# A change to a kernel

A Trainium2 kernel in raw Bass. Each change is traced through the code before it is run; then its result is given, and at the end why.

## The inputs

From the reference program:

~~~python
kernel_name = 'mk_perceiver_d1_seqx_r4_e4efa0'
~~~

The reference program's inputs, by name, type and shape:

~~~text
x: float32 [8, 64, 256]
ctx_1024: float32 [8, 1024, 256]
L0_xattn_Wq: float32 [256, 1024]
L0_xattn_Wkv: float32 [256, 2048]
L0_xattn_Wo: float32 [1024, 256]
L0_xattn_ln1_w: float32 [256]
L0_xattn_ln1_b: float32 [256]
L0_xattn_ln2_w: float32 [256]
L0_xattn_ln2_b: float32 [256]
L0_attn_norm_w: float32 [256]
L0_attn_norm_b: float32 [256]
L0_attn_W_in: float32 [256, 1024]
L0_attn_conv_w: float32 [512, 4]
L0_attn_conv_b: float32 [512]
L0_attn_x_proj_w: float32 [512, 33]
L0_attn_dt_w: float32 [512]
L0_attn_dt_b: float32 [512]
L0_attn_A_log: float32 [512, 16]
L0_attn_D: float32 [512]
L0_attn_W_out: float32 [512, 256]
L0_ffn_combine_weights: float32 [2048, 8]
L0_ffn_top_idx: int32 [512, 8]
L0_ffn_W1: float32 [8, 256, 1024]
L0_ffn_b1: float32 [8, 1024]
L0_ffn_W2: float32 [8, 1024, 256]
L0_ffn_b2: float32 [8, 256]
~~~

## The kernel

This version passes the check below. Parts that the changes do not touch are left out, as marked.

~~~python
from contextlib import ExitStack
import concourse.bass as bass
from concourse import mybir
F32 = mybir.dt.float32
F32R = mybir.dt.float32r
BF16 = mybir.dt.bfloat16
I32 = mybir.dt.int32
ALU = mybir.AluOpType
ACT = mybir.ActivationFunctionType
X = mybir.AxisListType.X
XY = mybir.AxisListType.XY
ds = bass.ds
P = 128
EPS = 1e-5
def perceiver_kernel(nc, x, ctx_in, Wq, Wkv, Wo, ln1_w, ln1_b, ln2_w, ln2_b,
                     norm_w, norm_b, W_in, conv_w, conv_b, x_proj_w, dt_w, dt_b, A_log, D_skip, W_out,
                     combine_w, top_idx, W1, b1, W2, b2, out):
    B, L, C = x.shape
    S = ctx_in.shape[1]
    INNER = Wq.shape[1]
    DH = 64
    HP = INNER // (2 * DH)
    CK = C // P
    SJ = S // P
    T = B * L
    TT = T // P
    BP = P // L
    DI = conv_w.shape[0]
    DT = DI // P
    TAPS = conv_w.shape[1]
    NS = A_log.shape[1]
    NX = x_proj_w.shape[1]
    E, _, FF = W1.shape
    FT = FF // P
    SC = top_idx.shape[0] // P
    RING = 4
    EG = E // RING
    ROUNDS = T // P
    SCALE = float(DH) ** -0.5
    GT = 4
    MISC = 8
    assert HP == MISC and C == 2 * P and P == 2 * L and SJ == 8 and TT * P == T == 512
    top = ExitStack()
    with top:
        def sem(name):
            return top.enter_context(nc.semaphore(name))
        def sb(stack, name, shape, dt=F32):
            return stack.enter_context(nc.sbuf_tensor(name, shape, dt))
        def row(v):
            return v.rearrange("(a d) -> a d", a=1)
# ... lines 51 to 53 left out
        psum = top.enter_context(nc.psum_tensor("psum", [P, 8, 512], F32))
# ... lines 55 to 109 left out
        def part(*shape):
            size = 1
            for n in shape:
                size *= n
            view = room[:, used[0]:used[0] + size]
            used[0] += size
            return view.rearrange("p (a b) -> p a b", b=shape[-1])
        win = part(CK, 2 * DI)
        wout = part(DT, C)
        NR = 64 + NX
# ... lines 120 to 140 left out
        before = sb(mam, "before", [P, P], BF16)
# ... lines 142 to 206 left out
        TWO = psum[:, 0:2, :]
        CUT = 364
        LG_A, LG_B = psum[:, 0:2, 0:CUT], psum[:, 2, 0:S + L - 2 * CUT]
        TP, PV, OC, MB = [psum[:, 3, :], psum[:, 4, :]], psum[:, 5, 0:C], psum[:, 6, :], psum[:, 7, :]
        XB = (0, 1, 3, 6)
        GB = (0, 6)
# ... lines 213 to 241 left out
        def count(b, hp):
            return HP * b + hp + 1
        def back(b, slot, hp, n):
            if hp >= n:
                return b, slot, hp - n
            if isinstance(b, int) and b == 0:
                return None
            return b - 1, 1 - slot, hp - n + HP
        def apart(eng):
            eng.sem_inc(s_apart, 1)
        def misc_count(b, m):
            return MISC * b + m + 1
        def misc_dst(slot, m, hi):
            if m < 4:
                k, a = m // 2, m % 2
                return (qk_hi if hi else qk_lo)[slot][:, k, a * HP // 2:(a + 1) * HP // 2]\
                    .rearrange("p h a l -> p (h a l)")
            h, k = m % 4 // 2, m % 2
            return (kvt_hi if hi else kvt_lo)[slot][:, k, h * 512:(h + 1) * 512]
        first_groups = list(zip(list(range(4, MISC)) + list(range(4)), (7, 2, 0, 1, 3, 4, 5, 6)))
        def half(slot):
            return slice(slot * L, (slot + 1) * L)
        def all_steps(loops, body, drain):
            body(0, 0, True, None)
            with loops.Fori(0, B // 2 - 1) as p:
                body(2 * p + 1, 1, True, None)
                body(2 * p + 2, 0, True, p)
            body(B - 1, 1, False, None)
            drain(B, 0, B // 2 - 1)
        def further_rounds(eng, do_round):
            eng.wait_ge(r_pos, 2)
            longest = eng.value_load(most_i[0:1, 0:1], min_val=0, max_val=T)
            with eng.If(longest > P):
                with eng.Fori(1, ROUNDS) as r:
                    do_round(r)
# ... lines 277 to 314 left out
            def load_expert(e, i):
                sp.dma_start(w1[i][:], W1[ds(e, 1)].rearrange("a (k p) n -> p (a k) n", p=P)).then_inc(ld_e[i], 16)
                sp.dma_start(w2[i][:], W2[ds(e, 1)].rearrange("a (k p) n -> p (a k) n", p=P)).then_inc(ld_e[i], 16)
# ... lines 318 to 333 left out
            def more_loads(r):
                for e in range(E):
                    sp.wait_ge(f_o, E * r + e - RING + 1)
                    load_expert(e, e % RING)
# ... lines 338 to 345 left out
            def link(ins):
                done[0] += 1
                ins.then_inc(s_pool, 1)
                pool.wait_ge(s_pool, done[0])
# ... lines 350 to 359 left out
            def queries(b):
                pool.wait_ge(s_misc, MISC * (b - 1) + 4)
                apart(pool)
                pool.wait_ge(s_lcur, 3 * b)
                apart(pool)
                for h in range(2):
                    rows = slice(h * DH, (h + 1) * DH)
                    pool.tensor_copy(q_cur[rows, :, h, :], q_t[rows, :, ds(b * L, L)]).then_inc(s_qcur, 1)
                    pool.wait_ge(s_qcur, 2 * b + h + 1)
            def latents(b, slot):
                rows = half(slot)
                flat = x_lat[:].rearrange("p t c -> p (t c)")
                pool.wait_ge(s_klo, b + 1)
                apart(pool)
                pool.tensor_copy(lat_cur[rows], flat[rows, ds((b - slot) * (C // BP), C)]).then_inc(s_lcur, 1)
                pool.wait_ge(s_lcur, 3 * b + 1)
                apart(pool)
                pool.tensor_scalar(cur_hi[rows], lat_cur[rows], 1.0, 0.0, ALU.mult, ALU.add).then_inc(s_lcur, 1)
                pool.wait_ge(s_lcur, 3 * b + 2)
                pool.tensor_tensor(cur_lo[rows], lat_cur[rows], cur_hi[rows].bitcast(F32), ALU.subtract)\
                    .then_inc(s_lcur, 1)
# ... lines 381 to 412 left out
            def body(b, slot, more, pair):
                if more:
                    queries(b + 1)
                    context(b + 1, 1 - slot)
                    latents(b + 1, 1 - slot)
                    pool.wait_ge(s_lcur, 3 * (b + 2))
# ... lines 419 to 462 left out
            def link(ins):
                done[0] += 1
                ins.then_inc(s_dve, 1)
                dve.wait_ge(s_dve, done[0])
            def stats(src, st, mv, j_n):
                for j in range(j_n):
                    last = dve.bn_stats(st[:, j, :], src[:, j, :])
                link(last)
                for j in range(j_n):
                    last = dve.bn_aggr(mv[:, j, :], st[:, j, :])
                return last
            def ctx_stats(b, part):
                if part == 0:
                    dve.wait_ge(ld_ctx, 16 * (b + 1))
                for j in range(part * SJ // 2, (part + 1) * SJ // 2):
                    last = dve.bn_stats(cstat[:, j, :], ctx_nat[:, j, :])
                if part == 1:
                    last.then_inc(s_cst, 1)
                    dve.wait_ge(s_cst, b + 1)
                    apart(dve)
                    for j in range(SJ):
                        last = dve.bn_aggr(cmv[:, j, :], cstat[:, j, :])
                    last.then_inc(s_cmv, 1)
            def misc_lo(b, slot, m, turn=None, where=MB):
                dve.wait_ge(s_mhi, misc_count(b, m if turn is None else turn))
                dve.tensor_tensor(misc_dst(slot, m, False), where,
                                  misc_dst(slot, m, True).bitcast(F32), ALU.subtract).then_inc(s_mlo, 1)
            def ctx_scale(b):
                dve.wait_ge(s_csh, b + 1)
                for j in range(SJ):
                    last = dve.tensor_scalar(ctx_nat[:, j, :], ctx_nat[:, j, :], crstd[:, j:j + 1],
                                             cshift[:, j:j + 1], ALU.mult, ALU.add)
                last.then_inc(s_cz, 1)
# ... lines 496 to 513 left out
            def tail_lo(part, now):
                b, slot, hp = now
                u = hp % 2
                high, low, where, t0, t1 = {"A": (s_hA, s_lA, TP[0], 0, 4), "B": (s_hB, s_lB, TP[1], 4, 8),
                                            "C": (s_hC, s_lC, TP[0], 8, 9)}[part]
                dve.wait_ge(high, count(b, hp))
                rows = slice(0, P) if part != "C" else half(slot)
                dve.tensor_tensor(pt_lo[u][rows, t0:t1, :],
                                  where[rows, 0:(t1 - t0) * P].rearrange("p (t m) -> p t m", m=P),
                                  pt_hi[u][rows, t0:t1, :].bitcast(F32), ALU.subtract).then_inc(low, 1)
# ... lines 524 to 557 left out
            def body(b, slot, more, pair):
                for hp in range(HP):
                    step(b, slot, hp, True, more, pair)
            def drain(b, slot, pair):
                step(b, slot, 0, False, False, pair)
                for hp in (1, 2, 3):
                    p3 = back(b, slot, hp, 3)
                    if p3[0] is not b:
                        dve.wait_ge(s_yt, count(p3[0], p3[2]))
                        dve.tensor_copy(y_t[:], OC[:, 0:C].rearrange("p (k m) -> p k m", k=CK)).then_inc(s_yte, 1)
                    if hp == 3:
                        dve.wait_ge(s_wo, pair + 1)
                        dve.tensor_tensor(x1[:, ds(pair, 1), :], x1[:, ds(pair, 1), :], MB[:, 0:C].unsqueeze(1),
                                          ALU.add).then_inc(s_woe, 1)
# ... lines 572 to 614 left out
            def picks(r):
                if not isinstance(r, int):
                    dve.wait_ge(f_cs, r)
                    dve.wait_ge(f_gat, EG * CK * r)
                    apart(dve)
                    dve.tensor_scalar(slot_of[:], slot_of[:], -float(P), None, ALU.add).then_inc(f_shift, 1)
                    dve.wait_ge(f_shift, r)
                    apart(dve)
                dve.tensor_tensor(pick[:].rearrange("p t e s -> p (t e) s"),
                                  iota_f[:].unsqueeze(1).to_broadcast((P, TT * E, P)),
                                  slot_of[:].rearrange("p t e -> p (t e)").unsqueeze(2).to_broadcast((P, TT * E, P)),
                                  ALU.is_equal).then_inc(f_pick, 1)
# ... lines 627 to 666 left out
                dve.tensor_tensor(read[i][:], state[i][:], psum[:, 5 + i:6 + i, :].to_broadcast((P, DT, T)),
                                  ALU.mult).then_inc(m_rd, 1)
            dve.wait_ge(m_zs, 1)
            for d in range(DT):
                dve.wait_ge(m_acc, NS + d)
                link(dve.scalar_tensor_tensor(out=conv[:, d, :], in0=xc[:, d, :], scalar=dvec[:, 3, d:d + 1],
                                              in1=psum[:, d, :], op0=ALU.mult, op1=ALU.add))
                dve.tensor_tensor(conv[:, d, :], conv[:, d, :], zs[:, d, :], ALU.mult).then_inc(m_y, 1)
            dve.wait_ge(m_x1m, 1)
            for t in range(TT):
                dve.wait_ge(m_yo, t + 1)
                dve.tensor_tensor(x1[:, t, :], x1[:, t, :], psum[:, 4 + t, 0:C], ALU.add).then_inc(m_out, 1)
            for t in range(TT):
                dve.wait_ge(m_out, t + 1)
                dve.bn_stats(fstat[:, t, :], x1[:, t, :]).then_inc(f_bn, 1)
            for t in range(TT):
                dve.wait_ge(f_bn, t + 1)
                last = dve.bn_aggr(fmv[:, t, :], fstat[:, t, :])
            last.then_inc(f_stat, 1)
            dve.wait_ge(f_rs, 1)
            for t in range(TT):
                last = dve.tensor_scalar(f_nat[:, t, :], x1[:, t, :], fmv[:, t, 0:1], frstd[:, t:t + 1],
                                         ALU.subtract, ALU.mult)
                last.then_inc(f_ln, 1)
            for t in range(TT):
                dve.wait_ge(f_hi_done, t + 1)
                dve.tensor_tensor(f_lo[:, t, :], f_nat[:, t, :], f_hi[:, t, :].bitcast(F32), ALU.subtract)\
                    .then_inc(f_lo_done, 1)
            def expert_round(r):
                dve.wait_ge(f_cs, r + 1)
                apart(dve)
                dve.tensor_reduce(coef_slot[:], psum[:, 4, 0:2 * E].rearrange("p (e h) -> p e h", h=2), X, ALU.add)\
                    .then_inc(f_cse, 1)
                dve.wait_ge(f_cse, r + 1)
                apart(dve)
                with dve.Fori(0, EG) as q:
                    for i in range(RING):
                        e = E * r + RING * q + i
                        dve.wait_ge(f_o, e + 1)
                        dve.tensor_scalar(o_s[:], psum[:, 4 + i % 2, 0:C], coef_slot[:, ds(RING * q + i, 1)], None,
                                          ALU.mult).then_inc(f_os, 1)
                        dve.wait_ge(f_oh, e + 1)
                        dve.tensor_tensor(o_lo[:], o_s[:], o_hi[:].bitcast(F32), ALU.subtract).then_inc(f_ol, 1)
                    dve.wait_ge(f_sc, EG * r + q + 1)
                    for k in range(CK):
                        dve.tensor_tensor(acc_t[:, k, :], acc_t[:, k, :], psum[:, 6 + k, :], ALU.add)\
                            .then_inc(f_sce, 1)
                    dve.wait_ge(f_sce, CK * (EG * r + q + 2))
            dve.wait_ge(f_b2e, CK)
            dve.sem_inc(f_sce, CK)
            expert_round(0)
            def next_round(r):
                picks(r)
                expert_round(r)
            further_rounds(dve, next_round)
            dve.sem_inc(f_all, ROUNDS)
            for t in range(TT):
                dve.wait_ge(f_fin, t + 1)
                dve.tensor_tensor(res_nat[:, t, :], x1[:, t, :], psum[:, t, 0:C], ALU.add).then_inc(f_done, 1)
        @block.scalar
        def _(act):
            for g in range(HP // 2):
                act.wait_ge(s_pwk, g + 1)
                act.activation(wk_t[:, 2 * g:2 * g + 2, :], TP[g % 2].rearrange("p (a c) -> p a c", c=C), ACT.Copy)\
                    .then_inc(s_pwke, 1)
            act.wait_ge(s_platt, 1)
            act.activation(latt[:], TWO, ACT.Copy).then_inc(s_pevac, 1)
            act.activation(latt_hi[:], TWO, ACT.Copy).then_inc(s_pevac, 1)
            for t in range(HP):
                act.wait_ge(s_pq, t + 1)
                act.activation(q_t[:, t, :], psum[:, 5 + t % 2, :], ACT.Copy).then_inc(s_pqe, 1)
            act.wait_ge(s_pqe, HP)
            act.wait_ge(s_id, 1)
            for h in range(2):
                rows = slice(h * DH, (h + 1) * DH)
                act.activation(q_cur[rows, :, h, :], q_t[rows, :, 0:L], ACT.Copy).then_inc(s_qcur, 1)
            def misc_hi(b, slot, m, turn=None, where=MB):
                act.wait_ge(s_misc, misc_count(b, m if turn is None else turn))
                act.activation(misc_dst(slot, m, True), where, ACT.Copy).then_inc(s_mhi, 1)
            def own_rows(b, slot):
                for src, dst in ((latt_hi, kvt_hi), (latt_lo, kvt_lo)):
                    act.activation(dst[slot][:, :, S:], src[:, :, ds(b * L, L)].bitcast(F32), ACT.Copy)\
                        .then_inc(s_own, 1)
            for n, (m, bank) in enumerate(first_groups):
                misc_hi(0, 0, m, n, psum[:, bank, :])
            act.wait_ge(s_pevac, 2)
            act.wait_ge(s_plo, 1)
            own_rows(0, 0)
            def tail_hi(part, now):
                b, slot, hp = now
                u = hp % 2
                turned, high, where, t0, t1 = {"A": (s_tA, s_hA, TP[0], 0, 4), "B": (s_tB, s_hB, TP[1], 4, 8),
                                               "C": (s_tC, s_hC, TP[0], 8, 9)}[part]
                act.wait_ge(turned, count(b, hp))
                rows = slice(0, P) if part != "C" else half(slot)
                act.activation(pt_hi[u][rows, t0:t1, :],
                               where[rows, 0:(t1 - t0) * P].rearrange("p (t m) -> p t m", m=P), ACT.Copy)\
                    .then_inc(high, 1)
            def mean_value(now):
                b, slot, hp = now
                act.wait_ge(s_pv, count(b, hp))
                act.wait_ge(s_rd, count(b, hp))
                before = back(b, slot, hp, 1)
                if before:
                    act.wait_ge(s_yt, count(before[0], before[2]))
                act.activation(y_n[:], PV, ACT.Copy, scale=rden[slot][:, hp:hp + 1]).then_inc(s_y, 1)
            def keep_out(now, pair):
                b, slot, hp = now
                act.wait_ge(s_o, count(b, hp))
                if slot == 0 and pair is not None:
                    act.wait_ge(s_wo, pair + 1)
                act.activation(o_t[:, hp, slot * L:(slot + 1) * L], OC[:, C:C + L], ACT.Copy).then_inc(s_oe, 1)
            def step(b, slot, hp, live, more, pair):
                p1, p2, p3 = (back(b, slot, hp, n) for n in (1, 2, 3))
                if p3:
                    mean_value(p3)
                if p1:
                    if p3:
                        act.wait_ge(s_pv, count(p3[0], p3[2]))
                    tail_hi("A", p1)
                    tail_hi("B", p1)
                if live:
                    act.wait_ge(s_nb, count(b, hp))
                    if p2:
                        act.wait_ge(s_tC, count(p2[0], p2[2]))
                    act.activation(prob[hp % 2][:, 0:2 * CUT].rearrange("p (a n) -> p a n", n=CUT), LG_A, ACT.Exp,
                                   bias=nbias[slot][:, hp:hp + 1], scale=SCALE,
                                   accum_out=den_part[slot][:, hp, 0:1])
                    act.activation(prob[hp % 2][:, 2 * CUT:], LG_B, ACT.Exp, bias=nbias[slot][:, hp:hp + 1],
                                   scale=SCALE, accum_out=den_part[slot][:, hp, 1:2]).then_inc(s_exp, 1)
                if p1:
                    tail_hi("C", p1)
                if p3:
                    keep_out(p3, pair if hp >= 3 else None)
                if more:
                    misc_hi(b + 1, 1 - slot, hp)
                    if hp == MISC - 1:
                        own_rows(b + 1, 1 - slot)
            def body(b, slot, more, pair):
                for hp in range(HP):
                    step(b, slot, hp, True, more, pair)
            def drain(b, slot, pair):
                step(b, slot, 0, False, False, None)
                for hp in (1, 2):
                    p3 = back(b, slot, hp, 3)
                    mean_value(p3)
                    keep_out(p3, None)
            all_steps(act, body, drain)
            act.wait_ge(ld_mam, 16 * 12)
            act.activation(a_neg[:], a_neg[:], ACT.Exp).then_inc(m_aneg, 1)
            act.wait_ge(m_aneg, 1)
            act.activation(a_neg[:], a_neg[:], ACT.Copy, scale=-1.0).then_inc(m_aneg, 1)
            act.wait_ge(m_xt, 2)
            act.activation(xn_t[:, 1, :], psum[:, 1, :], ACT.Identity, scale=nwb[:, 0, 1:2], bias=nwb[:, 1, 1:2])\
                .then_inc(m_xte, 1)
            act.wait_ge(m_pad, 2)
            for d in range(DT):
                act.wait_ge(m_xz, d + 1)
                act.activation(xpad[:, d, :, TAPS - 1:], psum[:, XB[d % 4], :].rearrange("p (b l) -> p b l", l=L),
                               ACT.Copy).then_inc(m_xze, 1)
                act.wait_ge(m_xze, d + 1)
                act.activation(conv[:, d, :].rearrange("p (b l) -> p b l", l=L), xpad[:, d, :, 0:L], ACT.Identity,
                               scale=convw[:, d, 0:1], bias=dvec[:, 0, d:d + 1]).then_inc(m_tap, 1)
            for d in range(DT):
                act.wait_ge(m_conv, d + 1)
                act.activation(xc[:, d, :], conv[:, d, :], ACT.Silu).then_inc(m_xc, 1)
            act.wait_ge(r_b1, 1)
            act.activation(b1_t[:], psum[:, 5, 0:E * FT], ACT.Copy).then_inc(r_b1e, 1)
            act.wait_ge(m_dbc, 1)
            act.activation(dbc[:], psum[0:NR, 2, :], ACT.Copy).then_inc(m_dhi, 1)
            act.activation(exp_warm[:, 0:1], a_neg[:, 0, 0:1], ACT.Exp)
            act.wait_ge(m_dt0, 2)
            for d in range(DT):
                act.activation(read[0][:, d, :], psum[:, 2, :], ACT.Abs, scale=dvec[:, 1, d:d + 1],
                               bias=dvec[:, 2, d:d + 1]).then_inc(s_act, 1)
            for d in range(DT):
                act.wait_ge(s_act, d + 1)
                act.activation(read[0][:, d, :], read[0][:, d, :], ACT.Exp, scale=-1.0).then_inc(s_act, 1)
            for d in range(DT):
                act.wait_ge(s_act, DT + d + 1)
                act.activation(read[1][:, d, :], read[0][:, d, :], ACT.Ln, bias=1.0).then_inc(m_dta, 1)
            def b_row(n):
                act.wait_ge(m_b, n + 1)
                if n == 2:
                    act.wait_ge(m_drv0, 1)
                elif n > 2:
                    act.wait_ge(m_drv, n - 2)
                act.activation(bmat[n % 2][:], psum[:, 4, :], ACT.Copy).then_inc(m_bs, 1)
            act.activation(exp_warm[:, 1:2], a_neg[:, 0, 0:1], ACT.Exp)
            for n in range(2):
                b_row(n)
            for n in range(NS):
                i = n % 2
                if n >= 2:
                    act.wait_ge(m_scan, n - 1)
                for d in range(DT):
                    if n == 0:
                        act.wait_ge(m_dts, d + 1)
                    last = act.activation(dec[i][:, d, :], dts[:, d, :], ACT.Exp, scale=a_neg[:, d, n:n + 1])
                last.then_inc(m_dec, 1)
                if n == 0:
                    for d in range(DT):
                        act.wait_ge(m_xz, DT + d + 1)
                        act.activation(zs[:, d, :], psum[:, XB[d % 4], :], ACT.Copy).then_inc(m_xze, 1)
                job = n - 5
                if 0 <= job < E:
                    act.wait_ge(f_turn, job + 1)
                    act.activation(pick_t[:, job, :], psum[:, 7, :], ACT.Copy).then_inc(f_turned, 1)
                elif job == E:
                    act.wait_ge(f_ct, 1)
                    act.activation(coef_t[:], psum[0:E, 7, :], ACT.Copy).then_inc(f_cte, 1)
                elif job == E + 1:
                    act.wait_ge(f_b2, 1)
                    act.activation(acc_t[:, 0, :], psum[:, 7, :], ACT.Copy).then_inc(f_b2e, 1)
                elif job == E + 2:
                    act.wait_ge(f_b2, 2)
                    act.activation(acc_t[:, 1, :], psum[:, 7, :], ACT.Copy).then_inc(f_b2e, 1)
                if n + 2 < NS:
                    b_row(n + 2)
            act.wait_ge(m_xze, 2 * DT)
            act.activation(zs[:], zs[:], ACT.Silu).then_inc(m_zs, 1)
            def turned(r, half):
                for e in range(half * RING, (half + 1) * RING):
                    act.wait_ge(f_turn, E * r + e + 1)
                    act.activation(pick_t[:, e, :], psum[:, 4 + e % RING, :], ACT.Copy).then_inc(f_turned, 1)
            def expert_round(r):
                for g in range(EG):
                    for k in range(CK):
                        act.wait_ge(f_gat, CK * EG * r + CK * g + k + 1)
                        act.activation(xg_t[:, k, g * RING:(g + 1) * RING, :],
                                       psum[:, GB[g] + k, :].rearrange("p (e s) -> p e s", s=P), ACT.Copy)\
                            .then_inc(f_gate, 1)
                with act.Fori(0, EG) as q:
                    for i in range(RING):
                        e = E * r + RING * q + i
                        for f in range(FT):
                            act.wait_ge(f_h, FT * e + f + 1)
                            act.activation(hid[:, f, :], psum[:, f % 4, 0:P], ACT.Gelu_apprx_tanh,
                                           bias=b1_t[:, ds(FT * (RING * q + i) + f, 1)]).then_inc(f_he, 1)
                        act.wait_ge(f_os, e + 1)
                        act.activation(o_hi[:], o_s[:], ACT.Copy).then_inc(f_oh, 1)
            for t in range(TT):
                act.wait_ge(f_ln, t + 1)
                act.activation(f_hi[:, t, :], f_nat[:, t, :], ACT.Copy).then_inc(f_hi_done, 1)
            expert_round(0)
            def next_round(r):
                turned(r, 0)
                turned(r, 1)
                expert_round(r)
            further_rounds(act, next_round)
        @block.tensor
        def _(pe):
            pe.wait_ge(s_id, 1)
            pe.wait_ge(ld_wk, 16)
            for g in range(HP // 2):
                if g >= 2:
                    pe.wait_ge(s_pwke, g - 1)
                for a in range(2):
                    for k in range(CK):
                        last = pe.transpose(TP[g % 2][:, (2 * a + k) * P:(2 * a + k + 1) * P],
                                            wk_nat[:, k, (2 * g + a) * P:(2 * g + a + 1) * P], ident[:])
                last.then_inc(s_pwk, 1)
            pe.wait_ge(s_pln, 1)
            for k in range(CK):
                for t in range(TT):
                    last = pe.transpose(psum[:, k, t * P:(t + 1) * P], x_lat[:, t, k * P:(k + 1) * P], ident[:])
            last.then_inc(s_platt, 1)
            pe.wait_ge(s_pevac, 1)
            pe.wait_ge(ld_wq, 16)
            for t in range(HP):
                if t >= 2:
                    pe.wait_ge(s_pqe, t - 1)
                for k in range(CK):
                    last = pe.matmul(psum[:, 5 + t % 2, :], wq_sb[:, k, t * P:(t + 1) * P], latt[:, k, :],
                                     start=(k == 0), stop=(k == CK - 1))
                last.then_inc(s_pq, 1)
            def misc(b, slot, m, after=None, where=MB):
                if after is not None:
                    pe.wait_ge(s_woe, after)
                if not (isinstance(b, int) and b == 0):
                    pe.wait_ge(s_mlo, misc_count(b, m) - 1)
                if m < 4:
                    k, a = m // 2, m % 2
                    if m == 0:
                        pe.wait_ge(s_qcur, 2 * b + 2)
                    for n in range(HP // 2):
                        hp = a * HP // 2 + n
                        last = pe.matmul(where[:, n * P:(n + 1) * P], wk_t[:, hp, k * P:(k + 1) * P],
                                         q_cur[:, hp].rearrange("p a l -> p (a l)"), start=True, stop=True)
                else:
                    h, k = m % 4 // 2, m % 2
                    if k == 0:
                        pe.wait_ge(s_cn, 2 * b + h + 1)
                    for j in range(4):
                        last = pe.transpose(where[:, j * P:(j + 1) * P], ctx_nat[:, 4 * h + j, k * P:(k + 1) * P],
                                            ident[:])
                last.then_inc(s_misc, 1)
            pe.wait_ge(s_pwke, HP // 2)
            for n, (m, bank) in enumerate(first_groups):
                if n == 2:
                    pe.wait_ge(s_plo, 1)
                if bank == 5:
                    pe.wait_ge(s_pqe, HP)
                misc(0, 0, m, where=psum[:, bank, :])
            def logits(b, slot, hp):
                for k in range(CK):
                    for q, x_ in ((qk_hi, kvt_hi), (qk_hi, kvt_lo), (qk_lo, kvt_hi)):
                        w = q[slot][:, k, hp].rearrange("p a l -> p (a l)")
                        first, final = k == 0 and q is qk_hi and x_ is kvt_hi, k == CK - 1 and q is qk_lo
                        for n in range(3):
                            x0, x1_ = n * CUT, min((n + 1) * CUT, S + L)
                            last = pe.matmul(psum[:, n, 0:x1_ - x0], w, x_[slot][:, k, x0:x1_],
                                             start=first, stop=final)
                last.then_inc(s_lg, 1)
            def turn(now, part):
                b, slot, hp = now
                if part == "C":
                    pe.wait_ge(s_lA, count(b, hp))
                    apart(pe)
                    if slot == 0:
                        last = pe.transpose(TP[0][0:L, 0:P], prob[hp % 2][:, S:S + L], ident[:])
                    else:
                        last = pe.matmul(TP[0][half(slot), 0:P], prob[hp % 2][:, S:S + L], ident[:],
                                         start=True, stop=True)
                    last.then_inc(s_tC, 1)
                    return
                before = back(b, slot, hp, 1)
                if before:
                    pe.wait_ge(s_lC, count(before[0], before[2]))
                for n, done in ((0, s_tA), (1, s_tB)):
                    for j in range(4):
                        last = pe.transpose(TP[n][:, j * P:(j + 1) * P],
                                            prob[hp % 2][:, (4 * n + j) * P:(4 * n + j + 1) * P], ident[:])
                    last.then_inc(done, 1)
            def times_rows(now):
                b, slot, hp = now
                pe.wait_ge(s_lC, count(b, hp))
                if hp == 0:
                    pe.wait_ge(s_klo, b + 1)
                    pe.wait_ge(s_lcur, 3 * b + 3)
                before = back(b, slot, hp, 1)
                if before:
                    pe.wait_ge(s_y, count(before[0], before[2]))
                u = hp % 2
                for j in range(SJ):
                    for w, x_ in ((pt_hi, kvn_hi), (pt_hi, kvn_lo), (pt_lo, kvn_hi)):
                        pe.matmul(PV, w[u][:, j, :], x_[slot][:, j, :],
                                  start=(j == 0 and w is pt_hi and x_ is kvn_hi), stop=False)
                rows = half(slot)
                for n, (w, x_) in enumerate(((pt_hi, cur_hi), (pt_hi, cur_lo), (pt_lo, cur_hi))):
                    last = pe.matmul(PV, w[u][rows, SJ, :], x_[rows], start=False, stop=(n == 2))
                last.then_inc(s_pv, 1)
            def turn_value(now):
                b, slot, hp = now
                pe.wait_ge(s_y, count(b, hp))
                before = back(b, slot, hp, 1)
                if before:
                    pe.wait_ge(s_oe, count(before[0], before[2]))
                for k in range(CK):
                    last = pe.transpose(OC[:, k * P:(k + 1) * P], y_n[:, k * P:(k + 1) * P], ident[:])
                last.then_inc(s_yt, 1)
            def head_out(now):
                b, slot, hp = now
                pe.wait_ge(s_yte, count(b, hp))
                for h in range(2):
                    for k in range(CK):
                        last = pe.matmul(OC[h * DH:(h + 1) * DH, C:C + L],
                                         wv[:, k, (2 * hp + h) * DH:(2 * hp + h + 1) * DH],
                                         y_t[:, k, h * L:(h + 1) * L], start=(k == 0), stop=(k == CK - 1))
                last.then_inc(s_o, 1)
            def out_proj(pair, seen, first=0, final=HP):
                pe.wait_ge(s_oe, HP * (2 * pair + 1) + final)
                pe.wait_ge(s_mlo, seen)
                for hp in range(first, final):
                    last = pe.matmul(MB[:, 0:C], o_t[:, hp, :], wo[:, hp, :], start=(hp == 0), stop=(hp == HP - 1))
                if final == HP:
                    last.then_inc(s_wo, 1)
            def step(b, slot, hp, live, more, pair):
                p1, p2, p3 = (back(b, slot, hp, n) for n in (1, 2, 3))
                if live:
                    if hp == 0:
                        pe.wait_ge(s_mlo, MISC * (b + 1))
                        pe.wait_ge(s_own, 2 * (b + 1))
                    if p1:
                        pe.wait_ge(s_exp, count(p1[0], p1[2]))
                    logits(b, slot, hp)
                if p1:
                    if not live:
                        pe.wait_ge(s_exp, count(p1[0], p1[2]))
                    turn(p1, "AB")
                if p3:
                    turn_value(p3)
                if slot == 0 and hp == 3 and pair is not None:
                    out_proj(pair, misc_count(b + 1, hp) - 1)
                if p2:
                    times_rows(p2)
                if p1:
                    turn(p1, "C")
                if p3:
                    head_out(p3)
                if more:
                    misc(b + 1, 1 - slot, hp, pair + 1 if slot == 0 and hp == 3 and pair is not None else None)
            def body(b, slot, more, pair):
                for hp in range(HP):
                    step(b, slot, hp, True, more, pair)
            def drain(b, slot, pair):
                step(b, slot, 0, False, False, None)
                turn_value(back(b, slot, 1, 3))
                times_rows(back(b, slot, 1, 2))
                head_out(back(b, slot, 1, 3))
                out_proj(pair, MISC * B, 0, HP - 2)
                turn_value(back(b, slot, 2, 3))
                head_out(back(b, slot, 2, 3))
                out_proj(pair, MISC * B, HP - 2, HP)
            pe.wait_ge(ld_wvo, 48)
            all_steps(pe, body, drain)
            for t in range(TT):
                pe.wait_ge(m_ln, t + 1)
                for k in range(CK):
                    last = pe.transpose(psum[:, k, t * P:(t + 1) * P], xn[:, t, k * P:(k + 1) * P], ident[:])
                    if t == TT - 1:
                        last.then_inc(m_xt, 1)
            pe.wait_ge(m_xte, 2)
            def in_proj(t):
                if t >= 4:
                    pe.wait_ge(m_xze, t - 3)
                for k in range(CK):
                    last = pe.matmul(psum[:, XB[t % 4], :], win[:, k, t * P:(t + 1) * P], xn_t[:, k, :],
                                     start=(k == 0), stop=(k == CK - 1))
                last.then_inc(m_xz, 1)
            for t in range(DT):
                in_proj(t)
            pe.wait_ge(r_oh, 1)
            for e in range(E):
                for j in range(SC):
                    last = pe.matmul(psum[:, 7, e * TT:(e + 1) * TT], onehot[:, j * E + e, :],
                                     onetile[:, j * E + e, :], start=(j == 0), stop=(j == SC - 1))
            last.then_inc(r_cnt, 1)
            in_proj(DT)
            in_proj(DT + 1)
            def list_slots():
                pe.wait_ge(r_val, 2)
                upto = psum[:, 7, 64:64 + TT * E].rearrange("p (t e) -> p t e", e=E)
                pe.matmul(upto, before[:], valid[:], start=True, stop=False)
                for t in range(TT - 1):
                    pe.matmul(upto[:, t + 1:, :], ones[:], valid[:, t:t + 1, :].to_broadcast((P, TT - 1 - t, E)),
                              start=False, stop=(t == TT - 2))
                for t in range(TT):
                    last = pe.matmul(psum[:, 7, 128:128 + E], ones[:], valid[:, t, :], start=(t == 0),
                                     stop=(t == TT - 1))
                last.then_inc(r_pre, 1)
            pe.wait_ge(ld_comb, 32)
            pe.transpose(psum[:, 5, 0:E * FT], b1_rows[:], ident[0:E * FT, 0:E * FT]).then_inc(r_b1, 1)
            for d in range(DT):
                pe.wait_ge(m_xc, d + 1)
                last = pe.matmul(psum[0:NR, 2, :], wxp[:, d, :], xc[:, d, :], start=(d == 0), stop=(d == DT - 1))
            last.then_inc(m_dbc, 1)
            list_slots()
            def spread(where, r):
                same = pair_r[:, r:r + 1].to_broadcast((NR, P))
                return pe.matmul(where, same, dbc[:], start=True, stop=True)
            pe.wait_ge(m_dlo, 1)
            pe.wait_ge(m_sel, 1)
            spread(psum[:, 2, :], 0)
            pe.wait_ge(r_b1e, 1)
            spread(psum[:, 5, :], 0).then_inc(m_dt0, 2)
            for t in range(DT + 2, 2 * DT):
                in_proj(t)
            def spread_in(n):
                if n >= 1:
                    pe.wait_ge(m_bs, n)
                spread(psum[:, 4, :], 1 + n).then_inc(m_b, 1)
            def spread_out(n):
                if n >= 2:
                    pe.wait_ge(m_rd, n - 1)
                spread(psum[:, 5 + n % 2, :], 1 + NS + n).then_inc(m_c, 1)
            def turn_pick(e, bank):
                for t in range(TT):
                    last = pe.transpose(psum[:, bank, t * P:(t + 1) * P], pick[:, t, e, :].bitcast(F32), ident[:])
                last.then_inc(f_turn, 1)
            spread_in(0)
            spread_in(1)
            pe.wait_ge(m_dtu, 1)
            spread_out(0)
            pe.wait_ge(m_xze, 2 * DT)
            spread_out(1)
            spread_in(2)
            for n in range(NS):
                if n + 3 < NS:
                    spread_in(n + 3)
                if n + 2 < NS:
                    spread_out(n + 2)
                pe.wait_ge(m_rd, n + 1)
                for d in range(DT):
                    last = pe.matmul(psum[:, d, :], ident[:], read[n % 2][:, d, :], start=(n == 0),
                                     stop=(n == NS - 1))
                    if n == NS - 1:
                        last.then_inc(m_acc, 1)
                if n < NS - 1:
                    last.then_inc(m_acc, 1)
                job = n - 2
                if 0 <= job < E:
                    if job == 0:
                        pe.wait_ge(f_pick, 1)
                        pe.wait_ge(r_pos, 2)
                    else:
                        pe.wait_ge(f_turned, job)
                    turn_pick(job, 7)
                elif job == E:
                    pe.wait_ge(f_turned, E)
                    for t in range(TT):
                        last = pe.transpose(psum[0:E, 7, t * P:(t + 1) * P], coef[:, t, :], ident[:])
                    last.then_inc(f_ct, 1)
                elif job == E + 1:
                    pe.wait_ge(f_cte, 1)
                    pe.wait_ge(ld_b2, 16)
                    pe.matmul(psum[:, 7, :], b2_sb[:, 0:P], coef_t[:], start=True, stop=True).then_inc(f_b2, 1)
                elif job == E + 2:
                    pe.wait_ge(f_b2e, 1)
                    pe.matmul(psum[:, 7, :], b2_sb[:, P:2 * P], coef_t[:], start=True, stop=True).then_inc(f_b2, 1)
            def turn_picks(r, half):
                for e in range(half * RING, (half + 1) * RING):
                    if half == 1:
                        pe.wait_ge(f_turned, E * r + e - RING + 1)
                    turn_pick(e, 4 + e % RING)
            pe.wait_ge(m_bs, NS)
            pe.wait_ge(m_rd, NS)
            pe.wait_ge(f_b2e, CK)
            for d in range(DT):
                pe.wait_ge(m_y, d + 1)
                for t in range(TT):
                    last = pe.matmul(psum[:, 4 + t, 0:C], conv[:, d, t * P:(t + 1) * P], wout[:, d, :],
                                     start=(d == 0), stop=(d == DT - 1))
                    if d == DT - 1:
                        last.then_inc(m_yo, 1)
            def slot_weights(r):
                pe.wait_ge(f_hl, 1)
                if not isinstance(r, int):
                    pe.wait_ge(f_turned, E * r + RING + 1)
                for e in range(E):
                    for t in range(TT):
                        last = pe.matmul(psum[:, 4, 2 * e:2 * e + 2], pick[:, t, e, :], coef_hl[:, t, e, :],
                                         start=(t == 0), stop=(t == TT - 1))
                last.then_inc(f_cs, 1)
            def expert_round(r):
                for g in range(EG):
                    for k in range(CK):
                        for t in range(TT):
                            for part in (f_hi, f_lo):
                                last = pe.matmul(psum[:, GB[g] + k, :], part[:, t, k * P:(k + 1) * P],
                                                 pick[:, t, g * RING:(g + 1) * RING, :].rearrange("p e s -> p (e s)"),
                                                 start=(t == 0 and part is f_hi), stop=(t == TT - 1 and part is f_lo))
                        last.then_inc(f_gat, 1)
                pe.wait_ge(f_gate, CK * (EG * r + 1))
                def to_tokens(q, i):
                    pe.wait_ge(f_ol, E * r + RING * q + i + 1)
                    if i == 0:
                        pe.wait_ge(f_gate, CK * EG * (r + 1))
                        pe.wait_ge(f_sce, CK * (EG * r + q + 1))
                    for k in range(CK):
                        for part in (o_hi, o_lo):
                            last = pe.matmul(psum[:, 6 + k, :], part[:, k * P:(k + 1) * P],
                                             pick_t[:, ds(RING * q + i, 1), :].rearrange("p e t -> p (e t)"),
                                             start=(i == 0 and part is o_hi), stop=(i == RING - 1 and part is o_lo))
                    return last
                apart(pe)
                with pe.Fori(0, EG) as q:
                    for i in range(RING):
                        e = E * r + RING * q + i
                        pe.wait_ge(ld_e[i], 32 * (EG * r + q + 1))
                        for f in range(FT):
                            if f >= 4:
                                pe.wait_ge(f_he, FT * e + f - 3)
                            for k in range(CK):
                                last = pe.matmul(psum[:, f % 4, 0:P], w1[i][:, k, f * P:(f + 1) * P],
                                                 xg_t[:, k, ds(RING * q + i, 1), :].rearrange("p e s -> p (e s)"),
                                                 start=(k == 0), stop=(k == CK - 1))
                            last.then_inc(f_h, 1)
                        if i > 0:
                            to_tokens(q, i - 1)
                        pe.wait_ge(f_he, FT * (e + 1))
                        if i == 0:
                            pe.wait_ge(f_cse, r + 1)
                        for f in range(FT):
                            last = pe.matmul(psum[:, 4 + i % 2, 0:C], hid[:, f, :], w2[i][:, f, :],
                                             start=(f == 0), stop=(f == FT - 1))
                        last.then_inc(f_o, 1)
                    to_tokens(q, RING - 1).then_inc(f_sc, 1)
            pe.wait_ge(m_out, TT)
            slot_weights(0)
            pe.wait_ge(f_lo_done, TT)
            expert_round(0)
            def next_round(r):
                pe.wait_ge(f_pick, r + 1)
                pe.wait_ge(f_sce, CK * (EG * r + 1))
                turn_picks(r, 0)
                turn_picks(r, 1)
                slot_weights(r)
                expert_round(r)
            further_rounds(pe, next_round)
            pe.wait_ge(f_all, ROUNDS)
            for t in range(TT):
                for k in range(CK):
                    last = pe.transpose(psum[:, t, k * P:(k + 1) * P], acc_t[:, k, t * P:(t + 1) * P], ident[:])
                last.then_inc(f_fin, 1)
_INS = ['x', 'ctx_1024', 'L0_xattn_Wq', 'L0_xattn_Wkv', 'L0_xattn_Wo', 'L0_xattn_ln1_w', 'L0_xattn_ln1_b',
        'L0_xattn_ln2_w', 'L0_xattn_ln2_b', 'L0_attn_norm_w', 'L0_attn_norm_b', 'L0_attn_W_in', 'L0_attn_conv_w',
        'L0_attn_conv_b', 'L0_attn_x_proj_w', 'L0_attn_dt_w', 'L0_attn_dt_b', 'L0_attn_A_log', 'L0_attn_D',
        'L0_attn_W_out', 'L0_ffn_combine_weights', 'L0_ffn_top_idx', 'L0_ffn_W1', 'L0_ffn_b1', 'L0_ffn_W2',
        'L0_ffn_b2']
_OUTS = [((8, 64, 256), 'float32')]
def kernel(**inputs):
    import numpy as _np
    import concourse.bacc as _bacc
    from concourse import mybir as _mybir
    from concourse.bass_utils import run_bass_kernel_spmd as _run
    nc = _bacc.Bacc("TRN2", target_bir_lowering=False, num_devices=1)
    arrays, args = {}, []
    for name in _INS:
        a = _np.ascontiguousarray(inputs[name])
        arrays[f"in_{name}_dram"] = a
        args.append(nc.dram_tensor(f"in_{name}_dram", a.shape, _mybir.dt.from_np(a.dtype), kind="ExternalInput").ap())
    for i, (shape, dtype) in enumerate(_OUTS):
        dt = _mybir.dt.from_np(_np.dtype(dtype))
        args.append(nc.dram_tensor(f"out_{i}_dram", shape, dt, kind="ExternalOutput").ap())
    perceiver_kernel(nc, *args)
    r = _run(nc, [arrays], core_ids=[0])
    got = tuple(r.results[0][f"out_{i}_dram"] for i in range(len(_OUTS)))
    return got[0]
~~~

## The check

Each version is built for the chip and then run in the instruction-level simulator with its race detector on. The run must end, and the outputs must be finite and agree with the reference within bounds. A version can fail by a data race, a semaphore race, a deadlock, NaN or inf, wrong values, a read of memory that it has not written, or a refusal by the build. The simulator fills memory that was never written with NaN and refuses most reads of bytes that still belong to an earlier tile.

## Change 1, to the kernel above

~~~diff
--- before.py
+++ after.py
@@ -864,7 +864,7 @@
                         act.wait_ge(m_dts, d + 1)
                     last = act.activation(dec[i][:, d, :], dts[:, d, :], ACT.Exp, scale=a_neg[:, d, n:n + 1])
                 last.then_inc(m_dec, 1)
-                if n == 0:
+                if n == 1:
                     for d in range(DT):
                         act.wait_ge(m_xz, DT + d + 1)
                         act.activation(zs[:, d, :], psum[:, XB[d % 4], :], ACT.Copy).then_inc(m_xze, 1)
~~~

### Trace

1. The single hunk changes `if n == 0:` to `if n == 1:` on the scalar queue, inside `for n in range(NS)`. It moves the block that waits on `m_xz`, reads PSUM banks `XB[d % 4]` (0, 1, 3, 6), writes `zs` and increments `m_xze`. The block goes from the first trip of the state loop to the second. No shape, tile or index changes.

2. Sizes. The state loop accumulates in `psum[:, d, :]` for `d in range(DT)` while banks 4 to 6 carry spreads and bank 7 the picks, so DT is at most 4. `XB` has four entries, and `in_proj` waits `m_xze, t - 3`, which fits DT = 4. `GB = (0, 6)` is indexed by g in EG, so EG = 2 and E = 8. Job E + 2 = 10 with `job = n - 5` falls at n = 15, and `acc_t[:, 1, :]` is filled only there, so NS is at least 16. The argument needs only NS > 2.

3. Are the z projections still available to the moved block? `in_proj(4)` to `in_proj(7)` wait for `m_xze` at 1, 2, 3 and 4. Those come from the earlier scalar loop `act.activation(xpad[...]...).then_inc(m_xze, 1)`, four increments. So `m_xz` can reach 8 without the moved block, and `act.wait_ge(m_xz, DT + d + 1)` (5 to 8) is met. The operands are the same PSUM reads and SBUF writes by ScalarE, which the Trainium skill's PSUM page allows.

4. Who waits for the moved increments? On the tensor queue the order is `spread_in(0)`, `spread_in(1)`, `pe.wait_ge(m_dtu, 1)`, `spread_out(0)`, `pe.wait_ge(m_xze, 2 * DT)`, `spread_out(1)`, `spread_in(2)`. The wait needs 8. The first four come from the `xpad` loop, and the last four only from the moved block among the printed lines. The scalar queue's own later `act.wait_ge(m_xze, 2 * DT)` agrees with that total.

5. The scalar queue before the loop: `for n in range(2): b_row(n)`. `b_row(0)` waits `m_b` at 1, met by `spread_in(0)`, and then raises `m_bs` to 1. `spread_in(1)` waits `m_bs` at 1 and raises `m_b` to 2. `b_row(1)` passes and `m_bs` becomes 2. No block here.

6. Trip n = 0 after the change. It waits `m_dts` up to DT, writes `dec[0]` and increments `m_dec` to 1. The z block is skipped. `job` is -5, so nothing happens there. Then `if n + 2 < NS: b_row(n + 2)` runs `b_row(2)`, whose first line is `act.wait_ge(m_b, n + 1)` with value 3.

7. Can `m_b` reach 3? It is raised by `spread(psum[:, 4, :], 1 + n).then_inc(m_b, 1)` in `spread_in`, and the third call is `spread_in(2)`. On the tensor queue that call stands after `pe.wait_ge(m_xze, 2 * DT)`. Sequencer waits hold everything behind them in the stream, so `m_b` is 2 until `m_xze` reaches 8.

8. Can `m_xze` reach 8? It stands at 4. The four remaining increments now sit in trip n = 1, behind `b_row(2)` of trip n = 0 on the same scalar stream. ScalarE's queue is in order, so they cannot be issued. The cycle is: scalar at `m_b` >= 3, needing tensor's `spread_in(2)`; tensor at `m_xze` >= 8, needing scalar's trip n = 1.

9. Could another engine break it? Part of the vector and pool code is left out (the lines before `read[i]`, for example). The printed `m_xze` increments already total exactly 2 * DT, and `m_b` is counted one per `spread_in`. An extra increment from elsewhere would let the tensor queue overwrite banks early in the original, so none is assumed.

10. In the original order, trip n = 0 copied the four z banks before `b_row(2)`, so the tensor wait was met before the scalar wait. That is the dependence the move reverses.

11. Middle and last trips: trip n = 7, job 2, and trip n = 15, job E + 2, are never reached, nor is `act.activation(zs[:], zs[:], ACT.Silu)`.

12. Does any race come first? Up to the stall, the scalar queue does only the dec of state 0 and two `b_row` copies, as before. The tensor queue halts before `spread_out(1)` and before the first accumulation into banks 0 to 3. The unread z data in banks 0, 1, 3 and 6 is therefore not overwritten, and no new access runs.

13. Forecast: one fault, present on every schedule. The scalar queue should stop at `act.wait_ge(m_b, 3)` and the tensor queue at `pe.wait_ge(m_xze, 8)`, each holding what the other needs, so the run is expected not to end.

Verdict before the run: it deadlocks (chance of passing: 2 in 100).

### Result

The version deadlocked.

~~~text
DeadlockException: Deadlock detected!
simulate(): machine quiescent with 41 timeline(s) still parked — deadlock:
  core 0 I-104: parked on SemWait { wait: SyncWait { sync_type: semaphore, id: 201, ant_name: Some("m_scan"), wait_mode: sem_ge_imm, wait_value: Some(16), wait_reg: None }, receive_overhead_ns: 0 }
  core 0 I-1541: parked on SemWait { wait: SyncWait { sync_type: semaphore, id: 198, ant_name: Some("m_z0"), wait_mode: sem_ge_imm, wait_value: Some(2), wait_reg: None }, receive_overhead_ns: 11 }
  core 0 I-2703: parked on SemWait { wait: SyncWait { sync_type: semaphore, id: 194, ant_name: Some("m_b"), wait_mode: sem_ge_imm, wait_value: Some(3), wait_reg: None }, receive_overhead_ns: 4 }
  core 0 I-485: parked on SemWait { wait: SyncWait { sync_type: semaphore, id: 197, ant_name: Some("m_dec"), wait_mode: sem_ge_imm, wait_value: Some(2), wait_reg: None }, receive_overhead_ns: 35 }
  core 0 I-6248: parked on SemWait { wait: SyncWait { sync_type: semaphore, id: 180, ant_name: Some("m_xze"), wait_mode: sem_ge_imm, wait_value: Some(8), wait_reg: None }, receive_overhead_ns: 29 }
[cut]
~~~

## Trying a fix

Steps 7 and 8 found it: I-2703's `m_b` 3 is `b_row(2)`, I-6248's `m_xze` 8 the tensor wait. `spread_in(2)` writes only bank 4, guarded by `m_bs`, so it can precede that wait; `spread_out(1)`, which writes z bank 6, cannot.

~~~diff
--- before.py
+++ after.py
@@ -1149,7 +1149,7 @@
             pe.wait_ge(m_dtu, 1)
             spread_out(0)
+            spread_in(2)
             pe.wait_ge(m_xze, 2 * DT)
             spread_out(1)
-            spread_in(2)
             for n in range(NS):
                 if n + 3 < NS:
~~~

`m_b` reaches 3 once `m_bs` is 2, so `b_row(2)` passes, trip 1 copies z and `m_xze` reaches 8. Banks 0, 1, 3 and 6 stay guarded until then, and every semaphore total is unchanged. The remaining risk is a left-out line that needs `m_c` at 2 before raising `m_drv0`, or that takes `m_bs` 3 as proof of the z copies; neither seems likely, so a pass is expected. Chance of passing: 92 in 100.

The patched version passed the check.

The pass confirms that moving `spread_in(2)` ahead of the wait ends the deadlock with z still copied at `n == 1`; the patched version was not run on a chip. The fault is cured, and the change is kept. `spread_out(1)` now also stands behind `m_bs` at 2, but the z copies already follow `b_row(1)`, so that wait adds no order to it. Delaying `b_row(2)` until after the z block is another place, untested.

## Why change 1 failed

The rule is the code's own: a wait holds all later work of its queue. Before the change the z block ran in trip 0 ahead of `b_row(2)`, so the tensor queue's wait was met before the scalar queue needed the third spread. The debugging page of the Trainium skill lists unsatisfiable semaphore waits as a cause of hangs, so a chip would hang too; not run.

The trace in hindsight. The forecast of a deadlock was right, and steps 7 and 8 decided it. Step 9 leaned on left-out vector and pool lines and guessed that no other engine raises `m_xze` or `m_b`; the result fits that, as both waits stayed unmet, and the patched version passes with only the tensor order changed. Step 2 inferred DT = 4, which the wait value 8 for `2 * DT` confirms, and its bound of at least 16 states fits the parked `m_scan` >= 16.

To carry over. When a block that increments a semaphore moves later on one queue, list the waits it now stands behind, and check that none of them needs an increment that another queue issues only after waiting, directly or through further queues, for the moved block.
